# A change to a kernel

A Trainium2 kernel in raw Bass. Each change is traced through the code before it is run; then its result is given, and at the end why.

## The inputs

From the reference program:

~~~python
kernel_name = 'mk_macaron_d1_jaxref_r8_b98d78'
_drawn_inputs = setup_inputs
def setup_inputs(seed: int=0):
    np.random.seed(seed)
    _w = jnp.asarray
    def _L0_attn_setup():
        import jax, jax.numpy as jnp
        import numpy as np
        B, N, D = (2, 256, 128)
        H = 16
        HD = D // H
        NEG = -1e+30
        key = jax.random.key(seed)
        ks = jax.random.split(key, 6)
        s = 0.02
        return {'x': jax.random.normal(ks[0], (B, N, D), dtype=jnp.float32), 'Wq': jax.random.normal(ks[1], (D, D), dtype=jnp.float32) * s, 'Wk': jax.random.normal(ks[2], (D, D), dtype=jnp.float32) * s, 'Wv': jax.random.normal(ks[3], (D, D), dtype=jnp.float32) * s, 'Wo': jax.random.normal(ks[4], (D, D), dtype=jnp.float32) * s, 'Wf': jax.random.normal(ks[5], (D, H), dtype=jnp.float32) * s}
    _L0_attn_in = _L0_attn_setup()
    def _L0_ffn_setup():
        import jax, jax.numpy as jnp
        import numpy as np
        TOP_K = 2
        key = jax.random.key(seed)
        k1, k2, k3 = jax.random.split(key, 3)
        B, S, H, E = (4, 256, 128, 8)
        hidden_states = jax.random.normal(k1, (B, S, H), dtype=jnp.float32)
        Wg = jax.random.normal(k2, (H, E), dtype=jnp.float32) * H ** (-0.5)
        We = jax.random.normal(k3, (E, H, H), dtype=jnp.float32) * H ** (-0.5)
        be = jnp.zeros((E, H), dtype=jnp.float32)
        return {'hidden_states': hidden_states, 'Wg': Wg, 'We': We, 'be': be}
    _L0_ffn_in = _L0_ffn_setup()
    _d = {'L0_attn_x': _L0_attn_in['x'], 'L0_attn_Wq': _L0_attn_in['Wq'], 'L0_attn_Wk': _L0_attn_in['Wk'], 'L0_attn_Wv': _L0_attn_in['Wv'], 'L0_attn_Wo': _L0_attn_in['Wo'], 'L0_attn_Wf': _L0_attn_in['Wf'], 'L0_ffn_Wg': _L0_ffn_in['Wg'], 'L0_ffn_We': _L0_ffn_in['We'], 'L0_ffn_be': _L0_ffn_in['be']}
    _x0 = _d['L0_attn_x']
    _d['L0_attn_x'] = jax.random.normal(jax.random.fold_in(jax.random.key(seed), 1), (16, 256, 128), dtype=_x0.dtype)
    del _x0
    return _d
def setup_inputs(seed=0):
    import zlib
    import numpy as np
    out = dict(_drawn_inputs(seed))
    spreads = {'L0_ffn_be': (0.0, 0.1)}
    factors = {'L0_attn_Wq': 8.0, 'L0_attn_Wk': 8.0, 'L0_attn_Wf': 7.049}
    for name, (base, spread) in spreads.items():
        noise = np.random.default_rng([zlib.crc32(name.encode()), seed]).standard_normal(out[name].shape)
        drawn = base * np.exp(spread * noise) if base else spread * noise
        out[name] = jnp.asarray(drawn.astype(out[name].dtype))
    for name, factor in factors.items():
        out[name] = (out[name] * factor).astype(out[name].dtype)
    return out
~~~

## The kernel

This version passes the check below. Parts that the changes do not touch are left out, as marked.

~~~python
import concourse.bass as bass
from concourse import mybir
from contextlib import ExitStack
FP32 = mybir.dt.float32
FP32R = mybir.dt.float32r
BF16 = mybir.dt.bfloat16
U32 = mybir.dt.uint32
ALU = mybir.AluOpType
ACT = mybir.ActivationFunctionType
AX = mybir.AxisListType
P = 128
EPS = 1e-5
BANK = 512
def at_least(eng, sem, value):
    if isinstance(value, int) and value <= 0:
        return
    eng.wait_ge(sem, value)
def wait_apart(eng, sem, value, counted):
    eng.wait_ge(sem, value)
    eng.sem_inc(counted, 1)
def run_steps(eng, step, first, last, body, unroll, after=None):
    lo, hi = body
    for i in range(first, lo):
        step(i, i)
        if after is not None:
            after(i)
    with eng.Fori(0, (hi - lo) // unroll) as k:
        for part in range(unroll):
            step(k * unroll + (lo + part), lo + part)
    for i in range(hi, last):
        step(i, i)
def run_layers(eng, moe1, attention, moe2, groups, seqs, after=None):
    def moe_steps(part, first, last, after=None):
        run_steps(eng, lambda i, s: [part(i, s, k) for k in range(4)], first, last, (2, groups - 2), 2, after)
    def beside(i_attention, moe, i_moe):
        for k in range(6):
            attention(i_attention, i_attention, k)
            if k < 4:
                moe(i_moe, i_moe, k)
    moe_steps(moe1, -2, groups - 2, after)
    beside(-2, moe1, groups - 2)
    beside(-1, moe1, groups - 1)
    run_steps(eng, lambda i, s: [attention(i, s, k) for k in range(6)], 0, seqs - 1, (2, 2 + (seqs - 4) // 3 * 3), 3)
    beside(seqs - 1, moe2, -2)
    beside(seqs, moe2, -1)
    beside(seqs + 1, moe2, 0)
    moe_steps(moe2, 1, groups)
def constants(nc, ctx, w, c):
    sem = lambda name: ctx.enter_context(nc.semaphore(name))
    experts_in, small_in, bias_in = sem("experts_in"), sem("small_in"), sem("bias_in")
    filled, zeroed, split_hi, bias_hi = sem("filled"), sem("bias_zeroed"), sem("split_hi"), sem("bias_hi")
    pool_made, weights_split = sem("pool_made"), sem("weights_split")
    E, D = c["E"], P
    def load_weights(sp):
        sp.dma_start(c["we"][:, :, :], w["We"].rearrange("e h d -> h e d")).then_inc(experts_in, 16)
        sp.dma_start(c["wg"][:, :], w["Wg"]).then_inc(experts_in, 16)
    def load_rest(sp):
        sp.wait_ge(zeroed, 1)
        for part in range(3):
            for q in range(4):
                row = 32 * part + q * E
                sp.dma_start(c["bias"][row:row + E, q * D:(q + 1) * D], w["be"]).then_inc(bias_in, 16)
        for name in ("Wq", "Wk", "Wv", "Wo", "Wf"):
            sp.dma_start(c[name][:, :], w[name]).then_inc(small_in, 16)
    def make(pool):
        nc.gpsimd.memset(c["minus_half"][:, :], -0.5).then_inc(pool_made, 1)
        nc.gpsimd.memset(c["ident"][:, :], 0.0).then_inc(filled, 1)
        nc.gpsimd.memset(c["bias"][:, :], 0.0).then_inc(zeroed, 1)
        pool.wait_ge(filled, 1)
        nc.gpsimd.affine_select(out=c["ident"][:, :], in_=c["ident"][:, :], compare_op=ALU.not_equal, fill=1.0,
                                base=0, pattern=[[-1, P]], channel_multiplier=1).then_inc(filled, 1)
        nc.gpsimd.iota(c["expert_no"][:, :], pattern=[[1, E]], base=0, channel_multiplier=0,
                       allow_small_or_imprecise_dtypes=True).then_inc(pool_made, 1)
        pool.wait_ge(pool_made, 2)
    def split_high(act):
        nc.scalar.preload_act_table_set("natural_log_exp_and_others")
        act.wait_ge(experts_in, 16 * 2)
        nc.scalar.activation(c["we_hi"][:, :], c["we"][:, :, :].rearrange("p e d -> p (e d)"), ACT.Copy).then_inc(split_hi, 1)
        nc.scalar.activation(c["wg_hi"][:, :], c["wg"][:, :], ACT.Copy).then_inc(split_hi, 1)
    def split_low(dve):
        dve.wait_ge(split_hi, 2)
        nc.vector.tensor_tensor(c["wg_lo"][:, :], c["wg"][:, :], c["wg_hi"][:, :].bitcast(FP32), ALU.subtract)
        nc.vector.tensor_tensor(c["we_lo"][:, :], c["we"][:, :, :].rearrange("p e d -> p (e d)"),
                                c["we_hi"][:, :].bitcast(FP32), ALU.subtract).then_inc(weights_split, 1)
        dve.wait_ge(pool_made, 2)
    def split_bias(dve):
        dve.wait_ge(bias_in, 16 * 12)
        nc.vector.tensor_copy(c["bias_split"][:, :], c["bias"][:, :]).then_inc(bias_hi, 1)
        dve.wait_ge(bias_hi, 1)
        nc.vector.tensor_tensor(c["bias_split"][64:96, :], c["bias"][64:96, :],
                                c["bias_split"][64:96, :].bitcast(FP32), ALU.subtract).then_inc(bias_hi, 1)
    return dict(load_weights=load_weights, load_rest=load_rest, make=make, split_high=split_high,
                           split_low=split_low, split_bias=split_bias, filled=filled, small_in=small_in,
                           weights_split=weights_split, bias_hi=bias_hi)
def moe_tiles(nc, ctx, E, Q, D):
    sb = lambda name, shape, dt: ctx.enter_context(nc.sbuf_tensor("m_" + name, shape, dt))
    stats = sb("stats", [P, Q, 6], FP32)
    moments = sb("moments", [P, 2, Q, 2], FP32)
    var_eps = sb("var_eps", [P, 2, Q], FP32)
    rstd = sb("rstd", [P, 2, Q], FP32)
    neg_mean = sb("neg_mean", [P, 2, Q], FP32)
    shift = sb("shift", [P, 2, Q], FP32)
    xn = sb("xn", [P, Q, D], FP32)
    xt_hi = sb("xt_hi", [P, 2, Q * P], FP32R)
    xt_lo = sb("xt_lo", [P, 2, Q * P], FP32R)
    best = sb("best", [P, Q, 8], FP32)
    best_no = sb("best_no", [P, Q, 8], U32)
    gap = sb("gap", [P, Q], FP32)
    egap = sb("egap", [P, Q], FP32)
    denom = sb("denom", [P, Q], FP32)
    g1 = sb("g1", [P, Q], FP32)
    g2 = sb("g2", [P, Q], FP32)
    hot1 = sb("hot1", [P, Q, E], FP32)
    hot2 = sb("hot2", [P, Q, E], FP32)
    gates = sb("gates", [P, 2, Q, E], FP32)
    gates3 = sb("gates3", [P, 3, Q * E], FP32R)
    gates_t = sb("gates_t", [3 * Q * E, P], FP32R)
    scaled = sb("scaled", [P, 2, 4, D], FP32)
    pair = sb("pair", [P, 2, 2, D], FP32)
    upper = sb("upper", [P, 2, D], FP32)
    lower = sb("lower", [P, 2, 4, D], FP32)
    return (stats, moments, var_eps, rstd, neg_mean, shift, xn, xt_hi, xt_lo,
            best, best_no, gap, egap, denom, g1, g2, hot1, hot2,
            gates, gates3, gates_t, scaled, pair, upper, lower)
def moe_layer(nc, ctx, c, made, tiles, banks, x_all, tag, x_dram=None, out_dram=None, before=None):
    E, Q, G = c["E"], 4, x_all.shape[1] // 4
    D = P
    sem = lambda name: ctx.enter_context(nc.semaphore(tag + name))
    (stats, moments, var_eps, rstd, neg_mean, shift, xn, xt_hi, xt_lo,
     best, best_no, gap, egap, denom, g1, g2, hot1, hot2,
     gates, gates3, gates_t, scaled, pair, upper, lower) = tiles
    y_low = [banks[0], banks[2]]
    y_high = [banks[1], banks[3]]
    gate_bank = banks[4]
    gates_t_view = gate_bank[0:3 * Q * E, P:2 * P]
    xt_bank = bias_bank = banks[5]
    logits = gate_bank[:, 0:Q * E].rearrange("p (q e) -> p q e", e=E)
    x_in = sem("x_in")
    stat_done, mom_done, eps_done = sem("stat_done"), sem("mom_done"), sem("eps_done")
    rstd_done, shift_done, xn_done = sem("rstd_done"), sem("shift_done"), sem("xn_done")
    xt_ready, hi_ready, lo_ready = sem("xt_ready"), sem("hi_ready"), sem("lo_ready")
    logits_ready, chain = sem("logits_ready"), sem("gate_chain")
    no_ready, egap_ready = sem("no_ready"), sem("egap_ready")
    gates_ready, gates_t_ready, gates_t_copied = sem("gates_ready"), sem("gates_t_ready"), sem("gates_t_copied")
    bias_ready, bias_added = sem("bias_ready"), sem("bias_added")
    y_ready, high_used = sem("y_ready"), sem("high_used")
    low_chain, pair_done, upper_done, upper_used = sem("low_chain"), sem("pair_done"), sem("upper_done"), sem("upper_used")
    stored, waited = sem("stored"), sem("waited")
    CH = 8
    def load_group(sp, g):
        at_least(sp, x_in, g * 16)
        sp.dma_start(x_all[:, bass.ds(g * Q, Q), :],
                     x_dram[bass.ds(g * (Q * P), Q * P), :].rearrange("(q p) d -> p q d", p=P)).then_inc(x_in, 16)
    def store(sp):
        with sp.Fori(0, G) as g:
            sp.wait_ge(upper_used, g * Q + Q)
            sp.dma_start(out_dram[bass.ds(g * (Q * P), Q * P), :].rearrange("(q p) d -> p q d", p=P),
                         x_all[:, bass.ds(g * Q, Q), :]).then_inc(stored, 16)
        sp.wait_ge(stored, 16 * G)
    def gpsimd(pool):
        def add_upper(i, q):
            t = i * Q + q
            pool.wait_ge(high_used, t + 1)
            nc.gpsimd.tensor_tensor(pair[:, q % 2], scaled[:, q % 2, 0:2], scaled[:, q % 2, 2:4],
                                    ALU.add).then_inc(pair_done, 1)
            pool.wait_ge(pair_done, t + 1)
            at_least(pool, upper_used, t - 1)
            nc.gpsimd.tensor_tensor(upper[:, q % 2], pair[:, q % 2, 0], pair[:, q % 2, 1],
                                    ALU.add).then_inc(upper_done, 1)
        def part(i, s, q):
            N, B, b, n = s + 2 < G, 0 <= s, s % 2, i + 3
            if B:
                add_upper(i, q)
            if q == 0 and N:
                pool.wait_ge(eps_done, n)
                nc.gpsimd.tensor_tensor(rstd[:, b], var_eps[:, b], c["minus_half"][:, 0:Q],
                                        ALU.pow).then_inc(rstd_done, 1)
                pool.wait_ge(rstd_done, n)
                nc.gpsimd.tensor_tensor(shift[:, b], neg_mean[:, b], rstd[:, b], ALU.mult).then_inc(shift_done, 1)
        return part
    def scalar(act):
        def experts(i, s, q):
            t = i * Q + q
            act.wait_ge(y_ready, t + 1)
            at_least(act, pair_done, t - 1)
            for j in range(4):
                last = nc.scalar.activation(scaled[:, q % 2, j], y_high[q % 2][:, j * D:(j + 1) * D], ACT.Copy,
                                            scale=gates[:, s % 2, q, 4 + j:5 + j])
            last.then_inc(high_used, 1)
        def part(i, s, q):
            b, n = s % 2, i + 3
            N, A, B = s + 2 < G, -1 <= s and s + 1 < G, 0 <= s
            if q == 0 and B:
                act.wait_ge(gates_t_ready, i + 1)
                nc.scalar.activation(gates_t[:, :], gates_t_view, ACT.Copy).then_inc(gates_t_copied, 1)
            if q == 3 and N:
                act.wait_ge(xt_ready, n)
                nc.scalar.activation(xt_hi[:, b], xt_bank[:, :], ACT.Copy).then_inc(hi_ready, 1)
            if B:
                experts(i, s, q)
            if q == 1 and A:
                act.wait_ge(chain, (i + 1) * CH + 2)
                nc.scalar.activation(egap[:, :], gap[:, :], ACT.Exp).then_inc(egap_ready, 1)
            if q == 1 and N:
                act.wait_ge(shift_done, n)
                for k in range(Q):
                    last = nc.scalar.activation(xn[:, k], x_all[:, bass.ds((i + 2) * Q + k, 1), :].rearrange("p a d -> p (a d)"),
                                                ACT.Identity, scale=rstd[:, b, k:k + 1], bias=shift[:, b, k:k + 1])
                last.then_inc(xn_done, 1)
        return part
    def vector(dve):
        tile = lambda t: x_all[:, bass.ds(t, 1), :].rearrange("p a d -> p (a d)")
        every = c["expert_no"][:, :].unsqueeze(1).broadcast_to([P, Q, E])
        def expert(i, s, q, j):
            t = i * Q + q
            if j == 0:
                dve.wait_ge(y_ready, t + 1)
            else:
                dve.wait_ge(low_chain, t * 4 + j)
            nc.vector.scalar_tensor_tensor(out=lower[:, q % 2, j], in0=y_low[q % 2][:, j * D:(j + 1) * D],
                                           scalar=gates[:, s % 2, q, j:j + 1],
                                           in1=tile(t) if j == 0 else lower[:, q % 2, j - 1],
                                           op0=ALU.mult, op1=ALU.add).then_inc(low_chain, 1)
        def finish(t, q):
            dve.wait_ge(upper_done, t + 1)
            dve.wait_ge(low_chain, t * 4 + 4)
            nc.vector.tensor_tensor(tile(t), lower[:, q % 2, 3], upper[:, q % 2], ALU.add).then_inc(upper_used, 1)
        def link(n, k, ins):
            ins.then_inc(chain, 1)
        def after_link(n, k):
            dve.wait_ge(chain, (n - 1) * CH + k)
        def part(i, s, q):
            N, A, B = s + 2 < G, -1 <= s and s + 1 < G, 0 <= s
            a, b, m, n = (s + 1) % 2, s % 2, i + 3, i + 2
            flat = gates[:, a].rearrange("p q e -> p (q e)")
            if q == 0 and B:
                dve.wait_ge(bias_ready, i + 1)
                xg = x_all[:, bass.ds(i * Q, Q), :].rearrange("p q d -> p (q d)")
                nc.vector.tensor_tensor(xg, xg, bias_bank[:, :], ALU.add).then_inc(bias_added, 1)
            if q == 0 and N:
                if x_dram is not None:
                    dve.wait_ge(x_in, m * 16)
                else:
                    dve.wait_ge(before["x_done"], 2 * m)
                for k in range(Q):
                    last = nc.vector.bn_stats(stats[:, k], tile((i + 2) * Q + k))
                last.then_inc(stat_done, 1)
            if B:
                if q == 0:
                    dve.wait_ge(bias_added, i + 1)
                expert(i, s, q, 0)
            if q == 0 and N:
                wait_apart(dve, stat_done, m, waited)
                for k in range(Q):
                    last = nc.vector.bn_aggr(moments[:, b, k], stats[:, k])
                last.then_inc(mom_done, 1)
            if q == 1 and A:
                wait_apart(dve, logits_ready, n, waited)
                for k in range(Q):
                    last = nc.vector.max(best[:, k], logits[:, k])
                link(n, 1, last)
            if q == 2 and A:
                dve.wait_ge(no_ready, n)
                nc.vector.tensor_tensor(hot1[:, :, :], every, best_no[:, :, 0:1].broadcast_to([P, Q, E]), ALU.is_equal)
                nc.vector.tensor_tensor(hot2[:, :, :], every, best_no[:, :, 1:2].broadcast_to([P, Q, E]), ALU.is_equal)
                dve.wait_ge(egap_ready, n)
                link(n, 3, nc.vector.tensor_scalar(denom[:, :], egap[:, :], 2.0, 2.0, ALU.mult, ALU.add))
            if q == 3 and A:
                after_link(n, 6)
                link(n, 7, nc.vector.tensor_tensor(gates[:, a], hot1[:, :, :], hot2[:, :, :], ALU.add))
            if B:
                expert(i, s, q, 1)
            if q == 0 and N:
                dve.wait_ge(mom_done, m)
                nc.vector.tensor_scalar(neg_mean[:, b], moments[:, b, :, 0], -1.0, None, ALU.mult)
                nc.vector.tensor_scalar(var_eps[:, b], moments[:, b, :, 1], EPS, None, ALU.add).then_inc(eps_done, 1)
            if q == 1 and A:
                after_link(n, 1)
                link(n, 2, nc.vector.tensor_tensor(gap[:, :], best[:, :, 1], best[:, :, 0], ALU.subtract))
                for k in range(Q):
                    last = nc.vector.max_index(best_no[:, k], best[:, k], logits[:, k])
                last.then_inc(no_ready, 1)
            if q == 2 and A:
                after_link(n, 3)
                link(n, 4, nc.vector.reciprocal(g1[:, :], denom[:, :]))
            if q == 3 and A:
                after_link(n, 7)
                nc.vector.tensor_copy(gates3[:, 0], flat)
                link(n, 8, nc.vector.tensor_copy(gates3[:, 2], flat))
            if B:
                expert(i, s, q, 2)
            if q == 3 and A:
                after_link(n, 8)
                nc.vector.tensor_tensor(gates3[:, 1], flat, gates3[:, 0].bitcast(FP32), ALU.subtract).then_inc(gates_ready, 1)
            if q == 3 and N:
                dve.wait_ge(hi_ready, m)
                nc.vector.tensor_tensor(xt_lo[:, b], xt_bank[:, :], xt_hi[:, b].bitcast(FP32), ALU.subtract).then_inc(lo_ready, 1)
            if B and not (s == 0 and q == 0):
                finish(i * Q + q - 1, (q - 1) % 2)
            if q == 2 and A:
                after_link(n, 4)
                nc.vector.tensor_tensor(hot1[:, :, :], hot1[:, :, :], g1[:, :].unsqueeze(2).broadcast_to([P, Q, E]), ALU.mult)
                link(n, 5, nc.vector.tensor_tensor(g2[:, :], egap[:, :], g1[:, :], ALU.mult))
            if B:
                expert(i, s, q, 3)
            if q == 2 and A:
                after_link(n, 5)
                link(n, 6, nc.vector.tensor_tensor(hot2[:, :, :], hot2[:, :, :], g2[:, :].unsqueeze(2).broadcast_to([P, Q, E]),
                                                   ALU.mult))
            if q == 3 and s == G - 1:
                finish(G * Q - 1, 1)
        return part
    def tensor(pe):
        def experts(i, s, q):
            t = i * Q + q
            b = s % 2
            at_least(pe, low_chain, (t - 1) * 4)
            at_least(pe, high_used, t - 1)
            hi, lo = xt_hi[:, b, q * P:(q + 1) * P], xt_lo[:, b, q * P:(q + 1) * P]
            H = 4 * D
            for k, (x_part, w_part) in enumerate(((hi, c["we_hi"]), (hi, c["we_lo"]), (lo, c["we_hi"]))):
                nc.tensor.matmul(y_low[q % 2][:, :], x_part, w_part[:, 0:H], start=k == 0, stop=k == 2)
                last = nc.tensor.matmul(y_high[q % 2][:, :], x_part, w_part[:, H:2 * H], start=k == 0, stop=k == 2)
            last.then_inc(y_ready, 1)
        def part(i, s, q):
            a, n = (s + 1) % 2, i + 2
            N, A, B = s + 2 < G, -1 <= s and s + 1 < G, 0 <= s
            if s == -1 and q == 0 and x_dram is not None:
                pe.wait_ge(made["weights_split"], 1)
            if s == -2 and q == 3 and x_dram is not None:
                pe.wait_ge(made["filled"], 2)
            if s == 0 and q == 0:
                if x_dram is not None:
                    pe.wait_ge(made["bias_hi"], 2)
                else:
                    pe.wait_ge(before["attn_done"], 4 * G - 1)
                    pe.wait_ge(before["wt_exp"], 2 * G * 12)
            if B:
                experts(i, s, q)
            if q == 0 and B:
                pe.wait_ge(gates_ready, i + 1)
                nc.tensor.transpose(gates_t_view, gates3[:, :, :].rearrange("p k n -> p (k n)").bitcast(FP32),
                                    c["ident"][:, :]).then_inc(gates_t_ready, 1)
                pe.wait_ge(gates_t_copied, i + 1)
                if A:
                    pe.wait_ge(lo_ready, n)
                nc.tensor.matmul(bias_bank[:, :], gates_t[:, :], c["bias_split"][:, :],
                                 start=True, stop=True).then_inc(bias_ready, 1)
            if q == 0 and A:
                pe.wait_ge(lo_ready, n)
                for k in range(Q):
                    hi, lo = xt_hi[:, a, k * P:(k + 1) * P], xt_lo[:, a, k * P:(k + 1) * P]
                    nc.tensor.matmul(logits[:, k], hi, c["wg_hi"][:, :], start=True, stop=False)
                    nc.tensor.matmul(logits[:, k], hi, c["wg_lo"][:, :], start=False, stop=False)
                    last = nc.tensor.matmul(logits[:, k], lo, c["wg_hi"][:, :], start=False, stop=True)
                last.then_inc(logits_ready, 1)
            if q == 3 and N:
                pe.wait_ge(xn_done, i + 3)
                if B:
                    pe.wait_ge(bias_added, i + 1)
                else:
                    at_least(pe, lo_ready, n)
                for k in range(Q):
                    last = nc.tensor.transpose(xt_bank[:, k * P:(k + 1) * P], xn[:, k], c["ident"][:, :])
                last.then_inc(xt_ready, 1)
        return part
    return dict(load_group=load_group, store=store, gpsimd=gpsimd, scalar=scalar, vector=vector, tensor=tensor,
                           tiles_done=upper_used, high_used=high_used)
def attention_layer(nc, ctx, c, made, banks, x_all, S_LEN, before):
    H, D = c["H"], P
    NSEQ = x_all.shape[1] // 2
    HD = D // H
    NG, NU = 4, H // 4
    ROWS = 3 * HD + 2
    KR = NG * ROWS
    KM = KR + 2
    SCALE = float(HD) ** -0.5
    N = S_LEN
    sb = lambda name, shape, dt: ctx.enter_context(nc.sbuf_tensor("a_" + name, shape, dt))
    sem = lambda name: ctx.enter_context(nc.semaphore("a_" + name))
# ... lines 381 to 439 left out
    LOADS = NG + 1
    raw = lambda tile: tile[(slice(None),) * len(tile.shape)].bitcast(FP32)
    q_dram = nc.dram_tensor("q_stage", (3, NG, 3 * HD, NU, N), FP32, kind="Internal").ap()
    k_dram = nc.dram_tensor("k_stage", (3, NG, ROWS, NU, N), FP32, kind="Internal").ap()
    def constant_rows(sp):
        sp.wait_ge(zeroed, 4)
        ones = ones_r[:, :].bitcast(FP32).rearrange("r (u n) -> r u n", u=NU)
        for b in range(3):
            for g in range(NG):
                sp.dma_start(raw(q_rows[b])[ROWS * g + 3 * HD:ROWS * (g + 1), NU * g:NU * (g + 1), :], ones).then_inc(ones_in, 16)
            sp.dma_start(raw(k_rows[b])[KR:KM, :, :], ones).then_inc(ones_in, 16)
    def sync(sp):
        def max_rows(i, s, t):
            for part, parts_done in enumerate((max_hi_done, max_lo_done)):
                sp.wait_ge(parts_done, i * 2 + t + 1)
                sp.dma_start(raw(q_rows[s % 3])[KR + part:KR + part + 1, :, t * P:(t + 1) * P],
                             raw(max_t[t])[:, part, :]).then_inc(max_in[t], 16)
        def step(i, s):
            if 0 <= s - 1 < NSEQ:
                max_rows(i - 1, s - 1, 1)
            if 0 <= s + 1 < NSEQ:
                b, n = (s + 1) % 3, i + 2
                if 0 <= s:
                    wait_apart(sp, scores_ready, i * 12 + 1, sp_waited)
                at_least(sp, wt_ready, (i - 1) * 12)
                sp.wait_ge(q_stored, n * 16 * 3)
                for g in range(NG):
# ... lines 467 to 485 left out
        run_steps(sp, step, -2, NSEQ + 2, (2, 2 + (NSEQ - 4) // 3 * 3), 3)
    def set_up_rows(pool, b):
        nc.gpsimd.memset(q_rows[b][:, :, :].bitcast(U32), 0).then_inc(zeroed, 1)
        nc.gpsimd.memset(v_sb[b][:, :, :, HD + 1:], 0.0)
        nc.gpsimd.memset(v_sb[b][:, :, :, HD:HD + 1], 1.0)
    def set_up_masks(pool):
        nc.gpsimd.memset(ones_r[:, :].bitcast(FP32), 1.0).then_inc(zeroed, 1)
        nc.gpsimd.memset(ones_row[:, :], 1.0)
        nc.gpsimd.memset(zero_row[:, :], 0.0)
        nc.gpsimd.memset(ident16[:, :], 0.0)
        nc.gpsimd.memset(mask16_t[:, :, :], 0.0)
        nc.gpsimd.memset(mask16[:, :, :], 0.0).then_inc(set_up, 1)
        pool.wait_ge(set_up, 1)
        nc.gpsimd.affine_select(out=ident16[:, :], in_=ident16[:, :], compare_op=ALU.not_equal, fill=1.0,
                                base=0, pattern=[[-1, P]], channel_multiplier=1)
        nc.gpsimd.affine_select(out=mask16_t[:, :, :], in_=mask16_t[:, :, :], compare_op=ALU.is_ge, fill=-1e30,
                                base=0, pattern=[[0, 4], [1, P]], channel_multiplier=-1)
        nc.gpsimd.affine_select(out=mask16[:, :, :], in_=mask16[:, :, :], compare_op=ALU.is_ge, fill=-1e30,
                                base=0, pattern=[[0, 4], [-1, P]], channel_multiplier=1).then_inc(set_up, 1)
        pool.wait_ge(set_up, 2)
    def gpsimd(pool):
        def part(i, s, j):
            if j == 0 and 0 <= s + 2 < NSEQ:
                n = i + 3
                pool.wait_ge(eps_done, n)
                nc.gpsimd.tensor_tensor(rstd[:, :], var_eps[:, :], c["minus_half"][:, 0:2], ALU.pow).then_inc(rstd_done, 1)
            if j == 5 and 0 <= s + 2 < NSEQ:
                n = i + 3
                pool.wait_ge(c_done, n)
                at_least(pool, c_stored, (n - 1) * 16 * 2)
                nc.gpsimd.tensor_tensor(c_parts[:, 0], neg_c[:, :], zero_row[:, :], ALU.add).then_inc(c_hi_done, 1)
                pool.wait_ge(c_hi_done, n)
                nc.gpsimd.tensor_tensor(c_parts[:, 1], neg_c[:, :], c_parts[:, 0].bitcast(FP32), ALU.subtract).then_inc(c_lo_done, 1)
        return part
    def order_columns(act):
        act.wait_ge(made["small_in"], 16 * 5)
        for ordered, name in ((wq_gdu, "Wq"), (wk_gdu, "Wk")):
            nc.scalar.activation(ordered[:, :].rearrange("p (g d u) -> p g d u", g=NG, u=NU),
                                 c[name][:, :].rearrange("p (g u d) -> p g d u", g=NG, u=NU), ACT.Copy).then_inc(w_ordered, 1)
    def scalar(act):
        def copy_max(i, s, t):
            act.wait_ge(max_t_ready, i * 2 + t + 1)
            at_least(act, max_in[t], i * 32)
            nc.scalar.activation(max_t[t][:, 0], side_bank[0:H, 0:P], ACT.Copy).then_inc(max_hi_done, 1)
        def exp(i, s, n):
            act.wait_ge(wt_ready, i * 12 + n + 1)
            if n % 2 == 0:
                at_least(act, av_done, i * 6 + n // 2 - 2)
            half = 4 * (n % 2)
            nc.scalar.activation(weights[n // 2 % 3][:, half:half + 4, :].rearrange("p h n -> p (h n)"),
                                 wt_bank[n % 2][:, :], ACT.Exp).then_inc(wt_exp, 1)
        def copy_out(i, s, t):
            act.wait_ge(av_done, i * 6 + (6 if t else 2))
            nc.scalar.activation(out_t[:, t], out_bank[t][:, :], ACT.Copy).then_inc(out_copied, 1)
        def part(i, s, j):
            S, X, T = 0 <= s < NSEQ, 0 <= s - 1 < NSEQ, 0 <= s - 2 < NSEQ
            V, F, n = 0 <= s + 1 < NSEQ, 0 <= s + 2 < NSEQ, i + 3
            if j == 0 and X:
                copy_max(i - 1, s - 1, 1)
            if j == 2 and V:
                act.wait_ge(v_ready, i + 2)
                at_least(act, av_done, (i - 1) * 6)
                nc.scalar.activation(v_sb[(s + 1) % 3][:, :, :, 0:HD].rearrange("p t h d -> p (t h) d"),
                                     side_bank[:, 0:2 * D].rearrange("p (n d) -> p n d", d=HD), ACT.Copy).then_inc(v_copied, 1)
            if j == 3 and S:
                copy_max(i, s, 0)
            if j == 3 and F:
                act.wait_ge(f_ready, n)
                nc.scalar.activation(f[:, :], proj_bank[0:H, 0:N], ACT.Copy).then_inc(f_copied, 1)
            if j == 4 and F:
                act.wait_ge(qk_ready, n)
                at_least(act, q_stored, (n - 1) * 16 * 3)
                at_least(act, k_stored, (n - 1) * 16 * 3)
                nc.scalar.activation(q_parts[:, 0, :], q_ps, ACT.Copy, scale=SCALE)
                nc.scalar.activation(k_parts[:, 0, :], k_ps, ACT.Copy).then_inc(qk_hi_done, 1)
            if X:
                exp(i - 1, s - 1, 2 * j)
            if j == 2 and F:
                act.wait_ge(xt_ready, n)
                nc.scalar.activation(xt[:, :], proj_bank[:, 0:N], ACT.Copy).then_inc(xt_copied, 1)
            if X:
                exp(i - 1, s - 1, 2 * j + 1)
            if j == 4 and X:
                copy_out(i - 1, s - 1, 0)
            if j == 2 and T:
                copy_out(i - 2, s - 2, 1)
            if j == 4 and F:
                act.wait_ge(neg_abs_done, n)
                nc.scalar.activation(exp_f[:, :], neg_abs[:, :], ACT.Exp).then_inc(exp_done, 1)
                act.wait_ge(exp_done, n)
                nc.scalar.activation(log_f[:, :], exp_f[:, :], ACT.Ln, bias=1.0).then_inc(log_done, 1)
            if j == 4 and T:
                act.wait_ge(attn_t_ready, i - 1)
                nc.scalar.activation(attn_t[:, :], side_bank[:, 0:N], ACT.Copy).then_inc(attn_t_copied, 1)
        return part
    def vector(dve):
        def tile(t):
            return x_all[:, bass.ds(t, 1), :].rearrange("p a d -> p (a d)")
        def row_max(i, s, p):
            dve.wait_ge(scores_ready, i * 12 + p + 1)
            t, first, heads = (0, 4 * p, 4) if p < 4 else (1, 2 * (p - 4), 2)
            nc.vector.tensor_reduce(neg_max[:, t, first:first + heads],
                                    score_bank[p % 2][:, :].rearrange("p (h n) -> p h n", h=heads),
                                    AX.X, ALU.max, negate=True).then_inc(max_done, 1)
        def low_max(i, s, t):
            dve.wait_ge(max_hi_done, i * 2 + t + 1)
            nc.vector.tensor_tensor(max_t[t][:, 1], side_bank[0:H, 0:P], max_t[t][:, 0].bitcast(FP32),
                                    ALU.subtract).then_inc(max_lo_done, 1)
        def normalise(i, s, t):
            dve.wait_ge(turned_ready, i * 2 + t + 1)
            out = out_bank[t][:, :].rearrange("p (n r) -> p n r", r=32)
            nc.vector.reciprocal(recip[:, t], out[:, :, HD]).then_inc(recip_done, 1)
            dve.wait_ge(recip_done, i * 2 + t + 1)
            nc.vector.tensor_tensor(attn[:, t].rearrange("p (g u) d -> p u g d", u=NU),
                                    out[:, :, 0:HD].rearrange("p (u g) d -> p u g d", u=NU),
                                    recip[:, t].rearrange("p (u g) -> p u g", u=NU).unsqueeze(3).broadcast_to([P, NU, NG, HD]),
                                    ALU.mult).then_inc(attn_done, 1)
        def part(i, s, j):
            S, X, T, F = 0 <= s < NSEQ, 0 <= s - 1 < NSEQ, 0 <= s - 2 < NSEQ, 0 <= s + 2 < NSEQ
            n = i + 3
            if S:
                row_max(i, s, 2 * j)
            if j == 0 and X:
                low_max(i - 1, s - 1, 1)
            if S:
                row_max(i, s, 2 * j + 1)
            if j == 0 and F:
                if s <= 0:
                    dve.wait_ge(before["tiles_done"], 2 * (s + 3) if s < 0 else 2 * NSEQ)
                for t in range(2):
                    last = nc.vector.bn_stats(stats[:, t], tile((i + 2) * 2 + t))
                last.then_inc(stat_done, 1)
                wait_apart(dve, stat_done, n, dve_waited)
                for t in range(2):
                    last = nc.vector.bn_aggr(moments[:, t], stats[:, t])
                last.then_inc(mom_done, 1)
                dve.wait_ge(mom_done, n)
                nc.vector.tensor_scalar(var_eps[:, :], moments[:, :, 1], EPS, None, ALU.add).then_inc(eps_done, 1)
            if j == 1 and F:
                dve.wait_ge(rstd_done, n)
                for t in range(2):
                    last = nc.vector.tensor_scalar(xn[:, t], tile((i + 2) * 2 + t), moments[:, t, 0:1], rstd[:, t:t + 1],
                                                   ALU.subtract, ALU.mult)
                last.then_inc(xn_done, 1)
            if j == 3 and S:
                low_max(i, s, 0)
            if j == 3 and F:
                dve.wait_ge(f_copied, n)
                nc.vector.scalar_tensor_tensor(out=neg_abs[:, :], in0=f[:, :], scalar=-1.0, in1=f[:, :],
                                               op0=ALU.mult, op1=ALU.min).then_inc(neg_abs_done, 1)
            if j == 3 and T:
                normalise(i - 2, s - 2, 1)
            if j == 4 and F:
                dve.wait_ge(qk_hi_done, n)
                nc.vector.scalar_tensor_tensor(out=q_parts[:, 1, :], in0=q_ps, scalar=SCALE,
                                               in1=q_parts[:, 0, :].bitcast(FP32), op0=ALU.mult, op1=ALU.subtract).then_inc(qk_lo_done, 1)
                nc.vector.tensor_tensor(k_parts[:, 1, :], k_ps, k_parts[:, 0, :].bitcast(FP32),
                                        ALU.subtract).then_inc(qk_lo_done, 1)
            if j == 5 and F:
                dve.wait_ge(log_done, n)
                nc.vector.scalar_tensor_tensor(out=log_sig[:, :], in0=f[:, :], scalar=0.0, in1=log_f[:, :],
                                               op0=ALU.min, op1=ALU.subtract).then_inc(log_sig_done, 1)
                dve.wait_ge(log_sig_done, n)
                at_least(dve, c_lo_done, n - 1)
                nc.vector.tensor_tensor_scan(neg_c[:, :], ones_row[:, :], log_sig[:, :], 0.0,
                                             ALU.mult, ALU.subtract).then_inc(c_done, 1)
            if j == 5 and X:
                normalise(i - 1, s - 1, 0)
            if j == 5 and T:
                dve.wait_ge(proj_ready, i - 1)
                pair = x_all[:, bass.ds((i - 2) * 2, 2), :].rearrange("p t d -> p (t d)")
                nc.vector.tensor_tensor(pair, pair, side_bank[:, 0:2 * D], ALU.add).then_inc(proj_added, 1)
        return part
    def tensor(pe):
        def scores(i, s, p):
            at_least(pe, max_done, i * 12 + p - 1)
            b, bank = s % 3, score_bank[p % 2]
            t, first, heads = (0, 4 * p, 4) if p < 4 else (1, 2 * (p - 4), 2)
            keys = (t + 1) * P
            for n in range(heads):
                h = first + n
                nc.tensor.matmul(bank[:, n * keys:(n + 1) * keys], q_rows[b][0:KR, h, t * P:(t + 1) * P],
                                 k_rows[b][0:KR, h % NU, 0:keys], start=n == 0, stop=False, skip_group_check=True)
            own = bank[:, :].rearrange("p (h n) -> p h n", h=heads)[:, :, keys - P:keys]
            nc.tensor.matmul(own, ident16[:, :], mask16[:, 0:heads, :], start=False, stop=True,
                             skip_group_check=True).then_inc(scores_ready, 1)
        def turned_scores(i, s, n):
            if n == 0:
                pe.wait_ge(max_in[0], (i + 1) * 32)
            if n == 4:
                pe.wait_ge(max_in[1], (i + 1) * 32)
            at_least(pe, wt_exp, i * 12 + n - 1)
            b, bank = s % 3, wt_bank[n % 2]
            t, u, jt = (0, n, 0) if n < 4 else (1, (n - 4) // 2, n % 2)
            diagonal = jt == t
            last = nc.tensor.matmul(bank[:, :], k_rows[b][0:KM, u, jt * P:(jt + 1) * P],
# ... lines 682 to 685 left out
        def times_v(i, s, k):
            pe.wait_ge(wt_exp, i * 12 + 2 * k + 2)
            if k == 0:
                at_least(pe, attn_done, i * 2 - 1)
            if k == 2:
                at_least(pe, attn_done, i * 2)
            b, w = s % 3, weights[k % 3]
            for half in range(2):
                for g in range(NG):
                    u, t, jt = (2 * k + half, 0, 0) if k < 2 else (k - 2, 1, half)
                    last = nc.tensor.matmul(out_bank[t][32 * g:32 * (g + 1), u * P:(u + 1) * P], v_sb[b][:, jt, NU * g + u, :],
                                            w[:, 4 * half + g, :], start=jt == 0, stop=jt == t)
            last.then_inc(av_done, 1)
        def turn_out(i, s, t):
            pe.wait_ge(out_copied, i * 2 + t + 1)
            for u in range(NU):
                last = nc.tensor.transpose(out_bank[t][:, u * P:(u + 1) * P], out_t[:, t, u * P:(u + 1) * P], c["ident"][:, :])
            last.then_inc(turned_ready, 1)
        def turn_max(i, s, t):
            pe.wait_ge(max_done, i * 12 + (12 if t else 4))
            nc.tensor.transpose(side_bank[0:H, 0:P], neg_max[:, t],
                                c["ident"][:, :]).then_inc(max_t_ready, 1)
        def part(i, s, j):
            S, X, T = 0 <= s < NSEQ, 0 <= s - 1 < NSEQ, 0 <= s - 2 < NSEQ
# ... lines 710 to 722 left out
            if j == 0 and X:
                pe.wait_ge(max_lo_done, (i - 1) * 2 + 1)
                at_least(pe, proj_added, i - 2)
                turn_max(i - 1, s - 1, 1)
            if j == 1 and V:
                if X:
                    pe.wait_ge(max_lo_done, i * 2)
                else:
                    at_least(pe, v_copied, i + 1)
                for t in range(2):
                    last = nc.tensor.matmul(side_bank[:, t * D:(t + 1) * D], xt[:, t * P:(t + 1) * P], c["Wv"][:, :],
                                            start=True, stop=True)
                last.then_inc(v_ready, 1)
            if j == 2 and F:
                at_least(pe, qk_lo_done, (n - 1) * 2)
                pe.wait_ge(xn_done, n)
                for t in range(2):
                    last = nc.tensor.transpose(proj_bank[:, t * P:(t + 1) * P], xn[:, t], c["ident"][:, :])
                last.then_inc(xt_ready, 1)
            if j == 3 and S:
                if V:
                    pe.wait_ge(v_copied, i + 2)
                else:
                    pe.wait_ge(max_lo_done, i * 2)
                turn_max(i, s, 0)
# ... lines 748 to 754 left out
            if j == 4 and T:
                if S:
                    pe.wait_ge(max_lo_done, i * 2 + 1)
                elif X:
                    pe.wait_ge(max_lo_done, i * 2)
                else:
                    pe.wait_ge(proj_added, i - 2)
                pe.wait_ge(attn_done, (i - 1) * 2)
# ... lines 763 to 784 left out
    return dict(constant_rows=constant_rows, sync=sync, set_up_rows=set_up_rows, set_up_masks=set_up_masks,
                           order_columns=order_columns, gpsimd=gpsimd, scalar=scalar, vector=vector, tensor=tensor,
                           x_done=proj_added, attn_done=attn_done, wt_exp=wt_exp)
def program(nc, x, Wq, Wk, Wv, Wo, Wf, Wg, We, be, out):
    B, N, D = x.shape
    H, E = Wf.shape[1], Wg.shape[1]
    T = B * N // P
    x_rows = x.rearrange("b n d -> (b n) d")
    out_rows = out.rearrange("b n d -> (b n) d")
    with ExitStack() as ctx:
        sb = lambda name, shape, dt: ctx.enter_context(nc.sbuf_tensor(name, shape, dt))
        banks = [ctx.enter_context(nc.psum_tensor(f"bank{i}", [P, BANK], FP32)) for i in range(8)]
# ... lines 797 to 810 left out
        Q, G = 4, T // 4
        tiles = moe_tiles(nc, ctx, E, Q, D)
        moe1 = moe_layer(nc, ctx, c, made, tiles, banks, x_all, "m1_", x_dram=x_rows)
        attention = attention_layer(nc, ctx, c, made, banks, x_all, N, before=moe1)
        moe2 = moe_layer(nc, ctx, c, made, tiles, banks[1:5] + [banks[0], banks[7]], x_all, "m2_",
                         out_dram=out_rows, before=attention)
        block = ctx.enter_context(nc.Block())
        @block.sync
        def _(sp):
            moe1["load_group"](sp, 0)
            made["load_weights"](sp)
            moe1["load_group"](sp, 1)
            made["load_rest"](sp)
            with sp.Fori(2, G) as g:
                moe1["load_group"](sp, g)
            attention["constant_rows"](sp)
            attention["sync"](sp)
            moe2["store"](sp)
        @block.gpsimd
        def _(pool):
            made["make"](pool)
            def after(i):
                if i < 1:
                    attention["set_up_rows"](pool, i + 2)
                else:
                    attention["set_up_masks"](pool)
            run_layers(pool, moe1["gpsimd"](pool), attention["gpsimd"](pool), moe2["gpsimd"](pool), G, B, after)
        @block.scalar
        def _(act):
            made["split_high"](act)
            def after(i):
                if i == -1:
                    attention["order_columns"](act)
            run_layers(act, moe1["scalar"](act), attention["scalar"](act), moe2["scalar"](act), G, B, after)
        @block.vector
        def _(dve):
            def after(i):
                if i == -2:
                    made["split_low"](dve)
                if i == -1:
                    made["split_bias"](dve)
            run_layers(dve, moe1["vector"](dve), attention["vector"](dve), moe2["vector"](dve), G, B, after)
        @block.tensor
        def _(pe):
            run_layers(pe, moe1["tensor"](pe), attention["tensor"](pe), moe2["tensor"](pe), G, B)
_INS = ["L0_attn_x", "L0_attn_Wq", "L0_attn_Wk", "L0_attn_Wv", "L0_attn_Wo", "L0_attn_Wf",
        "L0_ffn_Wg", "L0_ffn_We", "L0_ffn_be"]
def kernel(**inputs):
# ... lines 859 to 864 left out
    for name in _INS:
        a = _np.ascontiguousarray(inputs[name])
        arrays[f"in_{name}"] = a
        args.append(nc.dram_tensor(f"in_{name}", a.shape, _mybir.dt.from_np(a.dtype), kind="ExternalInput").ap())
    x = arrays["in_L0_attn_x"]
    args.append(nc.dram_tensor("out_x", x.shape, _mybir.dt.from_np(x.dtype), kind="ExternalOutput").ap())
# ... lines 871 to 874 left out
~~~

## The check

Each version is built for the chip and then run in the instruction-level simulator with its race detector on. The run must end, and the outputs must be finite and agree with the reference within bounds. A version can fail by a data race, a semaphore race, a deadlock, NaN or inf, wrong values, a read of memory that it has not written, or a refusal by the build. The simulator fills memory that was never written with NaN and refuses most reads of bytes that still belong to an earlier tile. The race detector takes semaphore waits and drains, with what follows from them, as order. Queue order serves between TensorE's matmuls and transposes, except in the row-tile case below; on another engine it does not order a compute instruction's write after an earlier compute instruction's read, whatever the distance. It also counts as data races, when nothing orders them, two engines on one PSUM bank and 32-partition quadrant, reads included; two matmuls from different row tiles of one tiling mode into one bank and quadrant; and two Pool instructions in which different Q7 cores both read or both write the same 16 partitions, the cores being counted from each operand's start partition. A wait on an engine's compute instruction covers its earlier compute instructions. Most reads of SBUF or PSUM bytes last written under another tensor's name are refused, padding included.

## Change 1, to the kernel above

~~~diff
--- before.py
+++ after.py
@@ -10,6 +10,7 @@
 AX = mybir.AxisListType
 P = 128
 EPS = 1e-5
+LOW = 3
 BANK = 512
 def at_least(eng, sem, value):
     if isinstance(value, int) and value <= 0:
@@ -115,20 +116,21 @@
     gates = sb("gates", [P, 2, Q, E], FP32)
     gates3 = sb("gates3", [P, 3, Q * E], FP32R)
     gates_t = sb("gates_t", [3 * Q * E, P], FP32R)
-    scaled = sb("scaled", [P, 2, 4, D], FP32)
+    scaled = sb("scaled", [P, 2, E - LOW, D], FP32)
     pair = sb("pair", [P, 2, 2, D], FP32)
+    four = sb("four", [P, 2, D], FP32)
     upper = sb("upper", [P, 2, D], FP32)
-    lower = sb("lower", [P, 2, 4, D], FP32)
+    lower = sb("lower", [P, 2, LOW, D], FP32)
     return (stats, moments, var_eps, rstd, neg_mean, shift, xn, xt_hi, xt_lo,
             best, best_no, gap, egap, denom, g1, g2, hot1, hot2,
-            gates, gates3, gates_t, scaled, pair, upper, lower)
+            gates, gates3, gates_t, scaled, pair, four, upper, lower)
 def moe_layer(nc, ctx, c, made, tiles, banks, x_all, tag, x_dram=None, out_dram=None, before=None):
     E, Q, G = c["E"], 4, x_all.shape[1] // 4
     D = P
     sem = lambda name: ctx.enter_context(nc.semaphore(tag + name))
     (stats, moments, var_eps, rstd, neg_mean, shift, xn, xt_hi, xt_lo,
      best, best_no, gap, egap, denom, g1, g2, hot1, hot2,
-     gates, gates3, gates_t, scaled, pair, upper, lower) = tiles
+     gates, gates3, gates_t, scaled, pair, four, upper, lower) = tiles
     y_low = [banks[0], banks[2]]
     y_high = [banks[1], banks[3]]
     gate_bank = banks[4]
@@ -144,7 +146,8 @@
     gates_ready, gates_t_ready, gates_t_copied = sem("gates_ready"), sem("gates_t_ready"), sem("gates_t_copied")
     bias_ready, bias_added = sem("bias_ready"), sem("bias_added")
     y_ready, high_used = sem("y_ready"), sem("high_used")
-    low_chain, pair_done, upper_done, upper_used = sem("low_chain"), sem("pair_done"), sem("upper_done"), sem("upper_used")
+    low_chain, pair_done, four_done = sem("low_chain"), sem("pair_done"), sem("four_done")
+    upper_done, upper_used = sem("upper_done"), sem("upper_used")
     stored, waited = sem("stored"), sem("waited")
     CH = 8
     def load_group(sp, g):
@@ -164,8 +167,10 @@
             nc.gpsimd.tensor_tensor(pair[:, q % 2], scaled[:, q % 2, 0:2], scaled[:, q % 2, 2:4],
                                     ALU.add).then_inc(pair_done, 1)
             pool.wait_ge(pair_done, t + 1)
+            nc.gpsimd.tensor_tensor(four[:, q % 2], pair[:, q % 2, 0], pair[:, q % 2, 1], ALU.add).then_inc(four_done, 1)
+            pool.wait_ge(four_done, t + 1)
             at_least(pool, upper_used, t - 1)
-            nc.gpsimd.tensor_tensor(upper[:, q % 2], pair[:, q % 2, 0], pair[:, q % 2, 1],
+            nc.gpsimd.tensor_tensor(upper[:, q % 2], four[:, q % 2], scaled[:, q % 2, 4],
                                     ALU.add).then_inc(upper_done, 1)
         def part(i, s, q):
             N, B, b, n = s + 2 < G, 0 <= s, s % 2, i + 3
@@ -182,10 +187,13 @@
         def experts(i, s, q):
             t = i * Q + q
             act.wait_ge(y_ready, t + 1)
-            at_least(act, pair_done, t - 1)
-            for j in range(4):
-                last = nc.scalar.activation(scaled[:, q % 2, j], y_high[q % 2][:, j * D:(j + 1) * D], ACT.Copy,
-                                            scale=gates[:, s % 2, q, 4 + j:5 + j])
+            at_least(act, upper_done, t - 1)
+            for e in (*range(4, E), 3):
+                y = y_low[q % 2] if e < 4 else y_high[q % 2]
+                if e == 3:
+                    act.wait_ge(low_chain, t * LOW + LOW)
+                last = nc.scalar.activation(scaled[:, q % 2, e - LOW], y[:, e % 4 * D:(e % 4 + 1) * D], ACT.Copy,
+                                            scale=gates[:, s % 2, q, e:e + 1])
             last.then_inc(high_used, 1)
         def part(i, s, q):
             b, n = s % 2, i + 3
@@ -216,15 +224,15 @@
             if j == 0:
                 dve.wait_ge(y_ready, t + 1)
             else:
-                dve.wait_ge(low_chain, t * 4 + j)
+                dve.wait_ge(low_chain, t * LOW + j)
             nc.vector.scalar_tensor_tensor(out=lower[:, q % 2, j], in0=y_low[q % 2][:, j * D:(j + 1) * D],
                                            scalar=gates[:, s % 2, q, j:j + 1],
                                            in1=tile(t) if j == 0 else lower[:, q % 2, j - 1],
                                            op0=ALU.mult, op1=ALU.add).then_inc(low_chain, 1)
         def finish(t, q):
             dve.wait_ge(upper_done, t + 1)
-            dve.wait_ge(low_chain, t * 4 + 4)
-            nc.vector.tensor_tensor(tile(t), lower[:, q % 2, 3], upper[:, q % 2], ALU.add).then_inc(upper_used, 1)
+            dve.wait_ge(low_chain, t * LOW + LOW)
+            nc.vector.tensor_tensor(tile(t), lower[:, q % 2, LOW - 1], upper[:, q % 2], ALU.add).then_inc(upper_used, 1)
         def link(n, k, ins):
             ins.then_inc(chain, 1)
         def after_link(n, k):
@@ -301,8 +309,6 @@
                 after_link(n, 4)
                 nc.vector.tensor_tensor(hot1[:, :, :], hot1[:, :, :], g1[:, :].unsqueeze(2).broadcast_to([P, Q, E]), ALU.mult)
                 link(n, 5, nc.vector.tensor_tensor(g2[:, :], egap[:, :], g1[:, :], ALU.mult))
-            if B:
-                expert(i, s, q, 3)
             if q == 2 and A:
                 after_link(n, 5)
                 link(n, 6, nc.vector.tensor_tensor(hot2[:, :, :], hot2[:, :, :], g2[:, :].unsqueeze(2).broadcast_to([P, Q, E]),
@@ -314,7 +320,7 @@
         def experts(i, s, q):
             t = i * Q + q
             b = s % 2
-            at_least(pe, low_chain, (t - 1) * 4)
+            at_least(pe, low_chain, (t - 1) * LOW)
             at_least(pe, high_used, t - 1)
             hi, lo = xt_hi[:, b, q * P:(q + 1) * P], xt_lo[:, b, q * P:(q + 1) * P]
             H = 4 * D
~~~

### Trace

1. The diff in order.
 - `LOW = 3` is added.
 - `scaled` becomes [P, 2, 5, D], `four` [P, 2, D] is new, and `lower` becomes [P, 2, 3, D]. The tuple is changed in both places.
 - Semaphore `four_done` is new in each layer.
 - Pool: a `four` add is inserted, and `upper` becomes `four` plus `scaled[..., 4]`.
 - ACT: the slot wait moves from `pair_done` to `upper_done`. Experts 4, 5, 6, 7, then 3 are scaled, and expert 3 reads `y_low` behind `low_chain >= 3t+3`.
 - DVE: `low_chain` counts three per tile, `finish` reads `lower[..., 2]`, and `expert(…, 3)` with its wait is removed.
 - PE: its wait becomes `low_chain >= (t-1)*3`.

2. Indices. `e - LOW` gives 1, 2, 3, 4 for e = 4..7 and 0 for e = 3. The column slice `e % 4 * D` parses as (e%4)*D: 0, 128, 256, 384, then 384 of `y_low` for expert 3. `gates[..., e:e+1]` matches each expert. Pool forms (s0+s2, s1+s3), then `four`, then adds s4. DVE accumulates experts 0, 1, 2 on the tile. All eight experts enter once, so only the fp32 summing order moves.

3. Counts on `low_chain`. Tile 0: increments 1, 2, 3; j=1 waits 1, j=2 waits 2, ACT waits 3. Tile 13: j=0 gives 40, j=1 waits 40, j=2 waits 41, ACT waits 42. Tile 31: ACT waits 96 and the total is 96. PE at tile t waits 3(t-1), which is all three reads of tile t-2, the previous user of that bank. Only DVE increments it.

4. Can ACT and DVE meet on `y_low[q % 2]`? ACT reads after `act.wait_ge(low_chain, t * LOW + LOW)`, when the DVE reads of tile t are complete. DVE next touches that bank at t+2, behind `y_ready`, and tile t+1 uses the other bank. PE rewrites the bank at t+2 after `at_least(pe, high_used, t - 1)`, which there has the value t+1. `high_used` now sits on the expert 3 activation, the last of the five, so the new read is covered.

5. `scaled` reuse. ACT at tile t overwrites the slot of t-2. Index 4 is read by the `upper` add, so `pair_done` would be too early. The new wait `upper_done >= t-1` is the `upper` add of t-2, and it covers the earlier `pair` read. For t = 0 and 1 it is skipped with nothing before it.

6. `four`: written before it is read? `pool.wait_ge(four_done, t + 1)` stands between write and read. Its rewrite at t against the read in `upper` of t-2 needs more than queue order. Pool at t first waits `high_used >= t+1`, and ACT got there only after `upper_done >= t-1`, so the read had finished. `pair` at t over its read by `four` of t-2 is covered by Pool's own `four_done` wait. `upper` at t keeps `upper_used >= t-1`, the `finish` of t-2. All Pool operands start at partition 0 in SBUF, so the core-to-partition mapping in the Trainium skill's "GPSIMD Engine Reference" is the same for each, and PSUM is not touched.

7. `lower`: `finish(t-2)` reads `lower[..., 2]`, which `expert(t, 2)` rewrites. Is the write ordered after the read on DVE? `finish(t-2)` is issued in the part of tile t-1. `expert(t, 2)` waits `low_chain >= 3t+2`, the completion of `expert(t, 1)`, issued later than that finish, which covers it. Slots 0 and 1 were read by experts of t-2. `expert(t, 0)` follows `y_ready`, whose PE work waited for 3(t-1).

8. Removed `expert(…, 3)` carried the wait `low_chain >= 4t+3`. Did another access lean on it? Right after it, link 6 has `after_link(n, 5)`, covering `hot2` and `g2`. In q = 3 the `gates` rewrite has `after_link(n, 6)`. `finish(t-1)` writes the tile read by `expert(t-1, 0)` behind its own `low_chain` wait. `best`, `stats`, `denom` and `g1` rewrites rest on `no_ready`, `mom_done` and `chain`, all still waited.

9. `gates` slot: link 7 at group i, q = 3 rewrites the slot used by group i-1. ACT's last read of it is at tile 4i-1. DVE at t = 4i+3 passed `y_ready`, so PE had `high_used >= 4i+2`. Ordered.

10. Does the new ACT wait close a cycle? ACT at tile t needs DVE through `expert(t, 2)`.
 - q = 0: DVE needs `bias_ready`; PE needs `gates_t_copied`, which ACT issues before `experts`. `eps_done` is produced without ACT.
 - q = 1: DVE needs `logits_ready` and its own links. ACT's `egap` and `xn` come after `experts`, and neither is awaited by DVE before its `expert(…, 2)` there.
 - q = 2: DVE waits `egap_ready`, which ACT issued in q = 1.
 - q = 3: DVE waits `hi_ready` only after expert 2, and ACT issues `xt_hi` before `experts` anyway, on PE transposes that need `xn_done` from q = 1.
 - `finish(t-1)` needs `upper_done >= t`, fed by ACT's tile t-1. ACT's `upper_done >= t-1` needs Pool's tile t-2, which needs `finish(t-4)`. No cycle.

11. The `beside` phases. On each engine attention part k precedes the moe part k. DVE's attention waits in k (`f_copied`, `qk_hi_done`, `log_done`, `turned_ready`) are fed by ACT or PE attention parts up to k, so never by an ACT moe part blocked at k. In moe2 step 0, DVE waits `x_done >= 6`, while much of attention is already done, and PE's `attn_done >= 31` was met by the t = 0 normalise one step before.

12. Handover of `y_low` banks from moe1 to attention. Some PE waits are in the left-out part lines. The exported counters grew stronger: `high_used` follows ACT's read and, through its wait, DVE's three reads; `upper_used` follows `upper_done` and hence `high_used`. No printed wait became weaker. For moe2, ACT's new read of banks 1 and 3 follows `y_ready`, so PE's guards reach it.

13. Tiles shared by both layers: moe2's first `scaled` and `four` writes follow attention work gated by `tiles_done >= 32`, hence moe1's last `upper_done`. Space grows by 1024 + 1024 - 1024 bytes per partition, which is small. Two semaphores are added. ACT reading PSUM fp32 with an SBUF pointer scale into SBUF is the existing form; the "PSUM — Partial Sum Buffer" page of the Trainium skill lets ScalarE read it.

14. Weighing: no fault was found. The riskiest new access is ACT's read of `y_low`, shared with DVE and PE; it is closed by `act.wait_ge(low_chain, t * LOW + LOW)` in front and `high_used` behind. The next is `four` reuse, closed through `upper_done` and `high_used`. The version is expected to pass.

Verdict before the run: it passes the check (chance of passing: 91 in 100).

### Result

The version passed the check.

## Why change 1 passed

A near version failed with a data race:

~~~text
PsumBankConflict: PSUM bank conflict (core 0): DVE READ(bank0) and the earlier Activation READ(bank0) both use PSUM bank 0, partitions 0-31, and nothing orders them: the earlier instruction is Activation instruction #17 and engine DVE is only synchronized with Activation instructions through #16.
Prior Instruction I-1032 : ACT Activation wait:S[m1_y_ready]>=1 out=[dt.float32@m_scaled_set:[[1280, 128], [1, 128]]] in=[dt.float32@bank0_set+384:[[512, 128], [1, 128]], 0, dt.float32@m_gates_set+3:[[64, 128], [1, 1]], 0] func=ActivationFunctionType.Copy 
[cut]
~~~

From that version to this one:

~~~diff
--- before.py
+++ after.py
@@ -189,6 +189,8 @@
             act.wait_ge(y_ready, t + 1)
             at_least(act, upper_done, t - 1)
-            for e in range(LOW, E):
+            for e in (*range(4, E), 3):
                 y = y_low[q % 2] if e < 4 else y_high[q % 2]
+                if e == 3:
+                    act.wait_ge(low_chain, t * LOW + LOW)
                 last = nc.scalar.activation(scaled[:, q % 2, e - LOW], y[:, e % 4 * D:(e % 4 + 1) * D], ACT.Copy,
                                             scale=gates[:, s % 2, q, e:e + 1])
~~~

Expert 3 moved from DVE to ACT, so two engines now read one `y_low` bank for the same tile. `y_ready` releases both at once, and the check counts two engines on one PSUM bank and quadrant as a race, reads included. The skill's PSUM page likewise reports `PSUM_COLLISION` for a ScalarE read against a VectorE read.

In front, ACT takes expert 3 last, after `act.wait_ge(low_chain, t * LOW + LOW)`. For tile 0 that is 3, the completion of DVE's three reads. Behind, expert 3 is the fifth activation and carries `high_used`. PE rewrites the bank at t+2 only after `high_used >= t+1`, and DVE reads it again only after that tile's `y_ready`.

The near version lacks the part in front; its `high_used`, on the later expert 7 activation, still covers the expert 3 read. Its `range(LOW, E)` puts e = 3 first, and at tile 0 that stands behind `y_ready` alone. The message names that activation, I-1032: `S[m1_y_ready]>=1`, `bank0_set+384`, `m_gates_set+3`, which is tile 0, expert 3. It is Activation #17, and DVE is synchronized only through #16, so DVE's read of bank 0 is unordered with it. The message names no id for the DVE instruction; it is likely one of tile 0's expert reads.

The slot reuse holds too: `scaled[..., 4]` is released by `upper_done >= t-1`, and `four` by the same count through `high_used`.

On a chip. No chip run of this version is shown, and a pass in the simulator leaves that open.

The trace in hindsight. Step 4 decided it, with step 3's counts: ACT waits 3 at tile 0, 42 at tile 13, 96 at tile 31, as recounted.

One phrase in step 5 is false: "For t = 0 and 1 it is skipped with nothing before it". In moe2 the tiles are shared, and moe1's tiles 30 and 31 used those two slots. Step 13 closes that through `tiles_done`, which reaches 32.

Step 11's claim about `turned_ready` rests on left-out lines, since the calls of `turn_out` are not printed. Step 12 says itself that some PE waits are left out. The pass settles both doubts for the simulator: no deadlock in the `beside` phases and no race at the bank handover.

To carry over. When part of a PSUM bank's reading moves to a second engine, check that a wait separates the two engines' reads of the same tile, since a shared ready count does not, and that the producer's reuse wait covers the last reader.
